# A change to a kernel

A Trainium2 kernel in raw Bass. Each change is traced through the code before it is run; then its result is given, and at the end why.

## The inputs

From the reference program:

~~~python
kernel_name = 'mk_metaformer_d2_conv_nchw128_r4_c515b0'
~~~

The reference program's inputs, by name, type and shape:

~~~text
x: float32 [4, 32, 28, 28]
L0_conv_w_shift1: float32 [32, 32, 1, 1]
L0_conv_w_add1: float32 [32, 32, 1, 1]
L0_conv_bn1_gamma: float32 [32]
L0_conv_bn1_beta: float32 [32]
L0_conv_bn1_mean: float32 [32]
L0_conv_bn1_var: float32 [32]
L0_conv_w_shift2: float32 [32, 32, 3, 3]
L0_conv_w_add2: float32 [32, 32, 3, 3]
L0_conv_bn2_gamma: float32 [32]
L0_conv_bn2_beta: float32 [32]
L0_conv_bn2_mean: float32 [32]
L0_conv_bn2_var: float32 [32]
L0_ffn_ffn_w1: float32 [33, 19, 32, 128]
L0_ffn_ffn_b1: float32 [33, 19, 128]
L0_ffn_ffn_w2: float32 [33, 19, 128, 32]
L0_ffn_ffn_b2: float32 [33, 19, 32]
L0_ffn_wq: float32 [33, 19, 32, 32]
L0_ffn_wk: float32 [33, 19, 32, 32]
L0_ffn_wv: float32 [33, 19, 32, 32]
L0_ffn_wo: float32 [33, 19, 32, 32]
L0_ffn_attn_mask: bool [33, 19]
L0_ffn_ffn_mask: bool [33, 19]
L1_conv_w1: float32 [32, 32, 3, 3]
L1_conv_b1: float32 [32]
L1_conv_w2: float32 [32, 32, 3, 3]
L1_conv_b2: float32 [32]
L1_conv_s_in: float32 [1]
L1_conv_s_a1: float32 [1]
L1_conv_s_a2: float32 [1]
L1_ffn_sigma: float32 [16]
L1_ffn_phi: float32 [1024, 16]
L1_ffn_M_u: float32 [4, 3, 32, 32]
L1_ffn_M_phi_plus: float32 [4, 16, 32, 32]
L1_ffn_M_phi_minus: float32 [4, 16, 32, 32]
L1_ffn_log_weights: float32 [4]
L1_ffn_gumbel: float32 [4]
~~~

## The kernel

This version passes the check below. Parts that the changes do not touch are left out, as marked.

~~~python
from contextlib import ExitStack, contextmanager
import concourse.bass as bass
from concourse import mybir
F32 = mybir.dt.float32
BF16 = mybir.dt.bfloat16
I32 = mybir.dt.int32
U32 = mybir.dt.uint32
U8 = mybir.dt.uint8
ALU = mybir.AluOpType
ACT = mybir.ActivationFunctionType
AX = mybir.AxisListType
ds = bass.ds
P = 128
NIMG, C, SIDE = 4, 32, 28
T = SIDE * SIDE
QU = T // 4
HT = T // 2
HROWS = SIDE // 2
PS_ = SIDE + 2
PADF = 904
NB, NOPS, HID = 33, 19, 128
STEPS = (3, 4, 3)
WARM = dict(inputs=6, means=4, squares=2, deviations=4, choice=8, weights=8, exponentials=2, sums=2, copies=11, evictions=3, relus=4, values=3)
SHORT = 7
OPW = 1024
QT, NQ = 112, 7
NK = 16
NPH = T // 2
QC, Q0 = (4 * QT, 3 * QT), (0, 4 * QT)
PR = 4
ADDS = (5, 4)
ADDED = (0, 5, 9)
LE, LO = NPH + 127, NPH + 128
MAGIC = 12582912.0
SCALE = float(C) ** -0.5
SEGS = [(0, 49, 3), (49, 98, 2), (98, 196, 1), (196, 392, 0)]
PC = dict(g=0, be=2, mu=4, va=6, cb=8, sc=10, lw=13, gu=17, sg=21, n=25)
# ... lines 38 to 44 left out
def on_scalar(c8, cg=0):
    return c8 in (1, 4, 6)
RG = 5
CQ = 8
NG = CQ + 9 * CQ
ON_ACT = [on_scalar(g % CQ) for g in range(NG)]
ACT_UPTO = [sum(ON_ACT[:g]) for g in range(NG + 1)]
DVE_UPTO = [g - a for g, a in enumerate(ACT_UPTO)]
# ... lines 53 to 66 left out
def build(nc, x, par, con, ws1, wa1c, wa1r, ws2, wa2c, wa2r, amt, fmt, fwa, fwb, aw,
          cw1, cw2, phe, pho, mpp, mpm, mu, out):
    with ExitStack() as ctx:
        def sb(name, shape, dt=F32):
            return ctx.enter_context(nc.sbuf_tensor(name, shape, dt))
        def sem(name):
            return ctx.enter_context(nc.semaphore(name))
        PS = ctx.enter_context(nc.psum_tensor("PS", [P, 8, 512], F32))
        X = sb("X", [P, T]); XN = sb("XN", [P, T])
        TMP = sb("TMP", [P, NIMG * PS_ * PS_])
        XC, SQ, SD, RS = (TMP[:, n * T:n * T + T] for n in range(4))
        SDC = sb("SDC", [P, QU]); RSC = sb("RSC", [P, QU]); Y1 = sb("Y1", [P, T])
# ... lines 79 to 81 left out
        pool_ = sb("pool_", [P, 2 * NQ * T + NK * (NPH + 1)])
        RING = pool_[:, 0:RG * NIMG * T].rearrange("p (n b t) -> p n b t", n=RG, b=NIMG)
        arena = pool_[:, 0:2 * NQ * T]
        HO = pool_[:, 2 * NQ * T:].rearrange("p (k t) -> p k t", k=NK)
        HIDT = arena[:, 0:4 * T].rearrange("p (n t) -> p n t", n=8)
        UEV = arena[:, 0:4 * T].rearrange("p (n t) -> p n t", n=8)
        HE = sb("HE", [P, NK, NPH])
        QZ = sb("QZ", [P, 4, T])
        Y1R = QZ
        PAR = sb("PAR", [P, PC["n"]]); CON = sb("CON", [P, CC["n"]])
        WS1 = sb("WS1", [P, P]); DMK = sb("DMK", [P, 1]); CORRN = sb("CORRN", [P, C])
        WA1 = sb("WA1", [P, CQ]); WA1R = sb("WA1R", [P, C])
        WS2 = sb("WS2", [P, 9, P]); WA2 = sb("WA2", [P, 9 * CQ]); WA2R = sb("WA2R", [P, 9 * C])
        BN = sb("BN", [P, 24])
        AMT = sb("AMT", [P, NOPS * NB], U8); FMT = sb("FMT", [P, NOPS * NB], U8)
        AMF = HSUM[:, 0:NOPS * NB]; KEYT = sb("KEYT", [P, NOPS * NB])
        LOOK = sb("LOOK", [P, NOPS * NB]); NEXT = sb("NEXT", [P, NOPS]); CAND = sb("CAND", [P, NOPS]); MX8 = sb("MX8", [P, 8])
        KMAX = sb("KMAX", [P, 1]); PREV = sb("PREV", [P, 1])
        KINT = sb("KINT", [P, 1], I32); PINT = sb("PINT", [P, 1], I32)
        W1R = sb("W1R", [P, HID + 1]); W2S = sb("W2S", [P, C + 1])
        B2C = sb("B2C", [P, 1])
        B1S = W2S[:, C:C + 1]; B2S = W1R[:, HID:HID + 1]
        W4R = sb("W4R", [P, 4, C])
        VT = sb("VT", [P, NIMG, NQ * C])
        TOPS = sb("TOPS", [P, 2 * NQ, NIMG]); REST = sb("REST", [P, NQ, NIMG])
        MB = sb("MB", [P, NQ, P], BF16); MROW = sb("MROW", [P, T], BF16)
        IDB = sb("IDB", [P, QT], BF16); MINUS = sb("MINUS", [P, QT], BF16)
        CEN = sb("CEN", [P, P])
        XS9 = Y1
        UT = WS2[:, 0:8, :]
        KEYS = Y1; QT_ = QZ[:, 0, :]
        NUM = RS; DEN = SD
        PT = arena[:, 0:PR * NIMG * QC[0]].rearrange("p (n b t) -> p n b t", n=PR, b=NIMG)
        ACC = arena[:, PR * NIMG * QC[0]:(PR + 1) * NIMG * QC[0]].rearrange("p (b t) -> p b t", b=NIMG)
        CW1 = sb("CW1", [P, 9 * P]); CW2 = sb("CW2", [P, 9 * P])
        CQ1 = sb("CQ1", [P, 9 * P], BF16); CQ2 = sb("CQ2", [P, 9 * P], BF16)
        XQP = H1P[:, 0:PADF // 2].bitcast(BF16); HQP = H1P[:, PADF // 2:PADF].bitcast(BF16)
        WS1N = CQ2[:, 0:2 * C].bitcast(F32)
        WS2N = CQ1[:, 0:9 * 2 * C].bitcast(F32).rearrange("p (k m) -> p k m", k=9)
        NMG = sb("NMG", [P, 1])
        WMX = sb("WMX", [P, 2]); WRW = sb("WRW", [P, 2]); QS = sb("QS", [P, 24])
        MPP = sb("MPP", [P, 4, P]); MPM = sb("MPM", [P, 4, P]); MSC = sb("MSC", [P, 4, P])
        ASEG = sb("ASEG", [P, 2, 4, P]); MUR = sb("MUR", [P, 4, 96]); MUS = sb("MUS", [P, 4, 96])
        MUL = sb("MUL", [P, 4, C]); ULAG = QZ
        WSM = sb("WSM", [P, 48]); WIX = sb("WIX", [P, 8], U32)
        UPZ = CW1[:, 0:2 + 1024]
        URV = CW2[:, 0:1024]
        def con_(name, w=None, rows=P):
            a = CC[name]
            return CON[0:rows, a:a + (w or P)]
        def par_(name, i=0, w=1):
            return PAR[:, PC[name] + i:PC[name] + i + w]
        def half(ap, h):
            return ap[:, h * HT:(h + 1) * HT]
        def quarter(ap, q):
            return ap[:, q * QU:(q + 1) * QU]
        def rows(ap, h, dh=0, dw=0):
            v = ap[:, 0:PS_ * PS_].rearrange("p (a b) -> p a b", a=PS_)
            return v[:, h * HROWS + dh:h * HROWS + dh + HROWS, dw:dw + SIDE]
        def bank(b, w=HT, rows_=slice(0, P)):
            return PS[rows_, b, 0:w]
        def window(tap):
            v = Y2R.rearrange("p b (r c) -> p b r c", r=PS_)
            return v[:, :, tap // 3:tap // 3 + SIDE, tap % 3:tap % 3 + SIDE]
        def inner(b0, h, n=2):
            v = Y2R.rearrange("p b (r c) -> p b r c", r=PS_)
            return v[:, b0:b0 + n, 1 + h * HROWS:1 + h * HROWS + HROWS, 1:1 + SIDE]
        def grid(ap):
            return ap.rearrange("p (a b) -> p a b", b=SIDE)
        SEL = {True: con_("sel1", 256).rearrange("p (c m) -> p c m", c=CQ),
               False: con_("sel2", 256).rearrange("p (c m) -> p c m", c=CQ)}
        def by_image(src, n, c0=0, w=None):
            return [(slice(32 * b, 32 * b + 32), bass.AP(src.tensor, c0 + 8 * n * b, [[32 * n, 4], [n, 8], [1, w or n]])) for b in range(NIMG)]
        s = {n: sem(n) for n in (
            "sp_woke idle_src corr_in ws_rep x_low_in x_in par_in con_in wa1_in w_a_in sum_in mask_in ws2_in cw_in strip_in mst_in "
            "cen_ready ln_mean ln_cent ln_sq ln_var ln_sd ln_rs ln_bc ln_out con_mean con_head "
            "bn_sd bn_ready bn_chain pads zeroed c1_done y1_ready y1_dve ring_free dve_unit act_unit adder_done "
            "h1_ready c2_done y2_ready s2_done s2_ready xs9_ready xs9_chain h2_ready x1_tmp x1_ready "
            "key_chain key_ready row_done decided "
            "ffn_wa ffn_wb att_w ffn_h1 hid_act hid_dve ffn_out ffn_h bias_kept att_proj keys_done q_done v_proj v_done "
            "sc_done st_done top_step top_split top_rows row_act row_dve exp_done acc_done den_done pv_done num_out den_out att_scaled att_wo att_h "
            "wmx_part wmx_rows wmx_row wmx_bc q_sc q_chain cq_chain cq_done x2_ready q_xin cc_done cv_relu cv_q x3_ready x3_sum "
            "wexp w_fill w_soft u_mixed w_chain sg_ready d_chain d_ready lags_in ut_done ut_ready urv_ready u_done uev_act uev_dve mix_done y_ready stored"
        ).split()}
        ctx.enter_context(nc.allow_non_contiguous_dma("weights' rows are short"))
        block = ctx.enter_context(nc.Block())
        @block.sync
        def _(sp):
            sp.dma_start(half(X, 0), half(x, 0)).then_inc(s["x_in"], 16)
            for q, rows_ in by_image(par, PC["n"], 0, PC["cb"]):
                sp.dma_start(PAR[q, 0:PC["cb"]], rows_).then_inc(s["par_in"], 16)
            sp.dma_start(PAR[:, PC["cb"]:], par[:, PC["cb"]:]).then_inc(s["par_in"], 16)
            sp.dma_start(WS1N, bass.AP(ws1.tensor, 0, [[C * P + C, NIMG], [P, C], [1, C]])).then_inc(s["wa1_in"], 16)
            sp.dma_start(WA1[:, :], bass.AP(wa1c.tensor, 0, [[CQ, 4], [C, C], [1, CQ]])).then_inc(s["wa1_in"], 16)
            for b in range(NIMG):
                for g in range(4):
                    sp.dma_start(WS2N[32 * b + 8 * g:32 * b + 8 * g + 8, :, :],
                                 bass.AP(ws2.tensor, (32 * g + 8 * b) * 9 * P + C * b, [[9 * P, 8], [P, 9], [1, C]])).then_inc(s["ws2_in"], 16)
            for q, rows_ in by_image(con, CC["n"], CC["dmask"], 1):
                sp.dma_start(DMK[q, :], rows_).then_inc(s["sum_in"], 16)
            for q, rows_ in by_image(wa1r, C):
                sp.dma_start(WA1R[q, :], rows_).then_inc(s["sum_in"], 16)
# ... lines 184 to 228 left out
        def _(g):
# ... lines 230 to 253 left out
            g.memset(MINUS[:, :], -1.0).then_inc(s["zeroed"], 1)
            g.tensor_copy(IDB[:, :], con_("ident", QT)).then_inc(s["zeroed"], 1)
            g.tensor_tensor(CEN[:, :], con_("ident"), con_("bones"), ALU.subtract).then_inc(s["cen_ready"], 1)
            g.wait_ge(s["ln_out"], 2)
            edge = Y2R.rearrange("p b (r c) -> p b r c", r=PS_)
# ... lines 259 to 266 left out
        def _(a):
            def norm(k, eps):
                for h in range(2):
                    if k == 0:
                        a.wait_ge(s["ln_cent"], h + 1)
                    else:
                        a.wait_ge(s["ln_mean"], 2 * k + h + 1)
                    a.activation(half(SQ, h), half(XC, h) if k == 0 else bank(h), ACT.Square).then_inc(s["ln_sq"], 1)
                a.wait_ge(s["ln_var"], k + 1)
                a.activation(SDC[:, :], bank(2, QU), ACT.Sqrt, bias=con_(eps, 1)).then_inc(s["ln_sd"], 1)
# ... lines 277 to 288 left out
            for h in range(2):
                a.wait_ge(s["c1_done"], h + 1)
                a.activation(Y1R[:, 0:2, h * HT:h * HT + HT], PS[:, 4 - 4 * h:6 - 4 * h, 0:HT], ACT.Copy).then_inc(s["y1_ready"], 1)
            a.wait_ge(s["y1_ready"], 2)
            a.wait_ge(s["y1_dve"], 2)
# ... lines 294 to 329 left out
                    a.wait_ge(s["ring_free"], g - RG + 1)
                    a.activation(RING[:, g % RG, :, :].rearrange("p b (r c) -> p b r c", r=SIDE), window(n // CQ), ACT.Abs,
                                 bias=WA2[:, n:n + 1], scale=-1.0).then_inc(s["act_unit"], 1)
            a.wait_ge(s["adder_done"], 2)
            for h in range(2):
                a.activation(half(SQ, h), bank(6 + h), ACT.Relu, bias=BN[:, 11:12], scale=BN[:, 9:10]).then_inc(s["h2_ready"], 1)
            norm(1, "eps5")
            a.wait_ge(s["decided"], 1)
            code = a.alloc_register("a_code"); na = a.alloc_register("a_na"); nf = a.alloc_register("a_nf")
            a.load(code, KINT[0:1, 0:1], bass_reorder=False)
            a.reg_mov(code, a.snap(code) & (OPW - 1))
            a.reg_mov(na, 0); a.reg_mov(nf, 0)
            chosen = a.alloc_register("a_chosen")
            a.reg_mov(chosen, 1)
            with active_steps(a, code) as c:
                with a.If((c & 1) > 0):
                    k = a.snap(na, min_val=0, max_val=NB)
                    for h in range(2):
                        a.wait_ge(s["att_proj"], k * 4 + (2 * h + 1))
                        a.activation(half(QT_, h), bank(h), ACT.Copy).then_inc(s["q_done"], 1)
                    a.activation(WSM[:, 44:45], con_("eps6", 1), ACT.Exp)
                    a.wait_ge(s["v_proj"], k + 1)
                    a.activation(VT[0:QT, :, :], PS[0:QT, 4:8, 0:C * NQ], ACT.Copy).then_inc(s["v_done"], 1)
                    a.wait_ge(s["top_rows"], k * 2 + 1)
                    a.activation(MROW[:, 0:QC[0]], bank(6, QC[0]), ACT.Copy).then_inc(s["row_act"], 1)
                    def sums_out(ch):
                        a.wait_ge(s["pv_done"], k * 14 + (NQ * ch + NQ))
                        a.activation(NUM[:, Q0[ch]:Q0[ch] + QC[ch]], bank(6, QC[ch]), ACT.Copy).then_inc(s["num_out"], 1)
                    for st in range(2 * NQ):
                        ch = st // NQ
                        for pair in range(2):
                            u = 2 * st + pair
                            a.wait_ge(s["st_done"], k * 28 + (u + 1))
                            if st >= PR:
                                a.wait_ge(s["pv_done"], k * 14 + (st - PR + 1))
                                was, at = (st - PR) // NQ, (st - PR) % NQ
                                if at <= ADDS[was]:
                                    a.wait_ge(s["acc_done"], k * ADDED[2] + (ADDED[was] + max(at, 1)))
                            a.activation(PT[0:QT, st % PR, 2 * pair:2 * pair + 2, 0:QC[ch]],
                                         PS[0:QT, 2 * (u % 3):2 * (u % 3) + 2, 0:QC[ch]], ACT.Exp, scale=SCALE).then_inc(s["exp_done"], 1)
                        if st == NQ:
                            sums_out(0)
                    sums_out(1)
                    a.wait_ge(s["att_wo"], k * 2 + 1)
                    a.activation(H[:, 0:QC[0]], bank(0, QC[0]), ACT.Copy).then_inc(s["att_h"], 1)
                    a.reg_add(na, na, 1)
                with a.If((c & 2) > 0):
# ... lines 377 to 380 left out
                    for u in range(0, 8, 2):
                        a.wait_ge(s["ffn_h1"], k * 8 + (u + 1))
                        a.activation(HIDT[:, u, :], bank(u), ACT.Relu, bias=B1S).then_inc(s["hid_act"], 1)
                    a.wait_ge(s["bias_kept"], k + 1)
                    for h in range(2):
# ... lines 386 to 415 left out
        def _(v):
            nln = 0
            nb = 1
            def bl(ins):
                nonlocal nb
                nb += 1
                ins.then_inc(s["bn_chain"], 1)
                v.wait_ge(s["bn_chain"], nb)
            def batch_norms():
                v.wait_ge(s["sum_in"], 16 * 12)
                v.tensor_reduce(BN[:, 2:3], WA1R[:, :], AX.X, ALU.add)
                bl(v.tensor_reduce(BN[:, 3:4], WA2R[:, :], AX.X, ALU.add))
                v.wait_ge(s["bn_sd"], 1)
                bl(v.reciprocal(BN[:, 4:6], BN[:, 0:2]))
                bl(v.tensor_tensor(BN[:, 6:8], BN[:, 4:6], par_("g", 0, 2), ALU.mult))
                v.tensor_scalar(BN[:, 8:10], BN[:, 6:8], -1.0, None, ALU.mult)
                v.wait_ge(s["con_in"], 16)
                bl(v.scalar_tensor_tensor(BN[:, 12:14], BN[:, 2:4], DMK[:, 0:1], par_("mu", 0, 2), ALU.mult, ALU.subtract))
                bl(v.tensor_tensor(BN[:, 14:16], BN[:, 12:14], BN[:, 6:8], ALU.mult))
                v.tensor_tensor(BN[:, 10:12], BN[:, 14:16], par_("be", 0, 2), ALU.add).then_inc(s["bn_ready"], 1)
            def norm(k, src, dst, between=None, after=None):
                for h in range(2):
                    if k == 0:
                        v.wait_ge(s["ln_mean"], h + 1)
                        v.tensor_tensor(half(XC, h), half(src, h), bank(h), ALU.subtract).then_inc(s["ln_cent"], 1)
                    else:
                        v.wait_ge(s["ln_sq"], 2 * k + h + 1)
# ... lines 443 to 453 left out
            def wl(ins):
                nonlocal nw
                nw += 1
                ins.then_inc(s["w_chain"], 1)
                v.wait_ge(s["w_chain"], nw)
            def gates():
                v.wait_ge(s["par_in"], 80)
                wl(v.tensor_tensor(WSM[:, 0:4], par_("lw", 0, 4), par_("gu", 0, 4), ALU.add))
                v.tensor_reduce(WSM[:, 13:14], WSM[:, 0:4], AX.X, ALU.max).then_inc(s["bn_chain"], 1)
                v.wait_ge(s["bn_chain"], 1)
                wl(v.tensor_scalar(WSM[:, 4:8], WSM[:, 0:4], WSM[:, 13:14], None, ALU.subtract))
# ... lines 465 to 470 left out
            for h in range(2):
                v.wait_ge(s["c1_done"], h + 1)
                v.tensor_copy(Y1R[:, 2:4, h * HT:h * HT + HT], PS[:, 6 - 4 * h:8 - 4 * h, 0:HT]).then_inc(s["y1_dve"], 1)
            v.wait_ge(s["y1_ready"], 2)
            v.wait_ge(s["y1_dve"], 2)
            v.wait_ge(s["wa1_in"], 32)
            for g in range(CQ):
                if not ON_ACT[g]:
                    if g >= RG:
                        v.wait_ge(s["ring_free"], g - RG + 1)
                    v.tensor_scalar(RING[:, g % RG, :, :], Y1R[:, :, :], WA1[:, g:g + 1], None,
                                    ALU.max).then_inc(s["dve_unit"], 1)
            batch_norms()
            v.wait_ge(s["cw_in"], 32)
            v.tensor_reduce(WMX[:, 0:1], CW1[:, :], AX.X, ALU.max, apply_absolute_value=True).then_inc(s["wmx_part"], 1)
            v.tensor_reduce(WMX[:, 1:2], CW2[:, :], AX.X, ALU.max, apply_absolute_value=True).then_inc(s["wmx_part"], 1)
            b4 = con_("blk4", NB, 1).unsqueeze(1).to_broadcast([1, NOPS, NB])
            kt = KEYT[0:1, :].rearrange("p (o b) -> p o b", o=NOPS)
            lk = LOOK[0:1, :].rearrange("p (o b) -> p o b", o=NOPS)
            def look_ahead():
                v.tensor_tensor(lk, b4, PREV[0:1, :].unsqueeze(2).to_broadcast([1, NOPS, NB]), ALU.is_lt)
                v.drain()
                v.tensor_tensor(lk, lk, kt, ALU.mult)
                v.drain()
                v.tensor_reduce(NEXT[0:1, :], lk, AX.X, ALU.max)
                v.drain()
                v.tensor_tensor(NEXT[0:1, :], NEXT[0:1, :], con_("opw", NOPS, 1), ALU.add)
                v.drain()
            def past():
                v.tensor_single_scalar(PINT[0:1, :], KINT[0:1, :], OPW - 4, ALU.bitwise_and)
                v.drain()
                v.tensor_copy(PREV[0:1, :], PINT[0:1, :])
                v.drain()
# ... lines 504 to 512 left out
            wl(v.tensor_tensor(WSM[:, 32:36], WSM[:, 28:32], WSM[:, 16:20], ALU.subtract))
            v.tensor_tensor(WSM[:, 24:28], WSM[:, 32:36], WSM[:, 16:20], ALU.add).then_inc(s["w_soft"], 1)
            nq = 0
            def ql(ins):
                nonlocal nq
                nq += 1
                ins.then_inc(s["q_chain"], 1)
                v.wait_ge(s["q_chain"], nq)
            def widest():
                v.wait_ge(s["wmx_rows"], 1)
                v.tensor_reduce(WRW[0:1, :], PS[0:1, 0, 0:256].rearrange("p (a b) -> p a b", a=2), AX.X, ALU.max).then_inc(s["wmx_row"], 1)
            def scales():
                v.wait_ge(s["wmx_bc"], 1)
                ql(v.tensor_scalar(QS[:, 0:2], PS[:, 1, 0:2], 1.0 / 127.0, None, ALU.mult))
                v.reciprocal(QS[:, 2:4], QS[:, 0:2]).then_inc(s["q_sc"], 1)
                ql(v.reciprocal(QS[:, 4:7], par_("sc", 0, 3)))
                ql(v.tensor_tensor(QS[:, 8:10], QS[:, 0:2], par_("sc", 0, 2), ALU.mult))
                ql(v.reciprocal(QS[:, 12:14], QS[:, 8:10]))
                ql(v.tensor_tensor(QS[:, 14:16], par_("cb", 0, 2), QS[:, 12:14], ALU.mult))
# ... lines 532 to 534 left out
            def box(step):
                if step == 0:
                    v.wait_ge(s["s2_ready"], 2)
                    v.tensor_tensor(hs, y2[:, :, 0:SIDE], y2[:, :, 1:1 + SIDE], ALU.add).then_inc(s["xs9_chain"], 1)
                else:
                    v.wait_ge(s["xs9_chain"], step)
                if step == 1:
                    v.tensor_tensor(hs, hs, y2[:, :, 2:2 + SIDE], ALU.add).then_inc(s["xs9_chain"], 1)
                if step == 2:
                    v.tensor_tensor(xs, hs[:, 0:SIDE, :], hs[:, 1:1 + SIDE, :], ALU.add).then_inc(s["xs9_chain"], 1)
                if step == 3:
                    v.tensor_tensor(xs, xs, hs[:, 2:2 + SIDE, :], ALU.add).then_inc(s["xs9_ready"], 1)
            nd = 0
            def dl(ins):
                nonlocal nd
                nd += 1
                ins.then_inc(s["d_chain"], 1)
# ... lines 552 to 567 left out
            def u_mixers(i):
                v.wait_ge(s["u_mixed"], i)
                if i == 0:
                    v.tensor_scalar(MUS[:, 0, :], MUR[:, 0, :], WSM[:, 24:25], None, ALU.mult).then_inc(s["u_mixed"], 1)
                else:
                    v.scalar_tensor_tensor(MUS[:, i, :], MUR[:, i, :], WSM[:, 24 + i:25 + i], MUS[:, i - 1, :],
                                           ALU.mult, ALU.add).then_inc(s["u_mixed"], 1)
            def quantised(i, step):
                src = (CW1, CW2)[i]
                if step == 0:
                    v.wait_ge(s["q_sc"], 1)
                    v.tensor_scalar(src[:, :], src[:, :], QS[:, 2 + i:3 + i], -128.0, ALU.mult, ALU.max).then_inc(s["cq_chain"], 1)
                if step == 1:
                    v.wait_ge(s["cq_chain"], 2 * i + 1)
                    v.tensor_scalar(src[:, :], src[:, :], 127.0, MAGIC, ALU.min, ALU.add).then_inc(s["cq_chain"], 1)
            def biases():
                ql(v.tensor_scalar(QS[:, 14:16], QS[:, 14:16], -2.0 ** 31, 2.0 ** 31, ALU.max, ALU.min))
                ql(v.tensor_scalar(QS[:, 16:18], QS[:, 14:16], MAGIC, -MAGIC, ALU.add, ALU.add))
                ql(v.tensor_tensor(QS[:, 18:20], QS[:, 14:16], QS[:, 14:16], ALU.mult))
                ql(v.tensor_scalar(QS[:, 18:20], QS[:, 18:20], 2.0 ** 44, None, ALU.is_lt))
                ql(v.tensor_tensor(QS[:, 16:18], QS[:, 16:18], QS[:, 14:16], ALU.subtract))
                ql(v.tensor_tensor(QS[:, 16:18], QS[:, 16:18], QS[:, 18:20], ALU.mult))
                ql(v.tensor_tensor(QS[:, 16:18], QS[:, 16:18], QS[:, 14:16], ALU.add))
                ql(v.tensor_tensor(QS[:, 10:12], QS[:, 16:18], QS[:, 8:10], ALU.mult))
            v.wait_ge(s["mask_in"], 32)
            nk = 0
            def kl(ins):
                nonlocal nk
                nk += 1
                ins.then_inc(s["key_chain"], 1)
                v.wait_ge(s["key_chain"], nk)
# ... lines 599 to 602 left out
            for c in range(2):
                v.tensor_copy(inner(0, 1, 4)[64 * c:64 * c + 64],
                              PS[64:128, 0:4, 0:HT].rearrange("p b (r c) -> p b r c", r=HROWS)).then_inc(s["y2_ready"], 1)
            v.wait_ge(s["y2_ready"], 4)
            v.wait_ge(s["w_a_in"], 64)
            for n in range(9 * CQ):
# ... lines 609 to 629 left out
                if not ON_ACT[g]:
                    v.wait_ge(s["ring_free"], g - RG + 1)
                    v.tensor_scalar(RING[:, g % RG, :, :].rearrange("p b (r c) -> p b r c", r=SIDE), window(n // CQ),
                                    WA2[:, n:n + 1], None, ALU.max).then_inc(s["dve_unit"], 1)
            kl(v.scalar_tensor_tensor(KEYT[0:1, :], KEYT[0:1, :], 2.0, AMF[0:1, :], ALU.mult, ALU.add))
            kl(v.tensor_scalar(AMF[0:1, :], KEYT[0:1, :], 0.0, None, ALU.is_gt))
            af = AMF[0:1, :].rearrange("p (o b) -> p o b", o=NOPS)
            kl(v.tensor_tensor(af, af, b4, ALU.mult))
            v.tensor_tensor(kt, kt, af, ALU.add).then_inc(s["key_ready"], 1)
            v.memset(PREV[0:1, :], 1e6).then_inc(s["key_ready"], 1)
            v.wait_ge(s["key_ready"], 2)
            look_ahead()
            for h in range(2):
                v.wait_ge(s["h2_ready"], h + 1)
                v.tensor_tensor(half(XC, h), half(SQ, h), half(XN, h), ALU.add).then_inc(s["x1_tmp"], 1)
                v.wait_ge(s["x1_tmp"], h + 1)
                v.scalar_tensor_tensor(half(X1, h), half(XC, h), 0.0, half(X, h), ALU.max, ALU.add).then_inc(s["x1_ready"], 1)
            v.wait_ge(s["x1_ready"], 2)
            norm(1, X1, lambda h: half(H, h))
            def decide(count):
                v.wait_ge(s["row_done"], count)
                row = PS[0:1, 6, 0:NOPS]
                v.tensor_reduce(KMAX[0:1, :], row, AX.X, ALU.max)
                v.drain()
                v.scalar_tensor_tensor(CAND[0:1, :], row, KMAX[0:1, :], NEXT[0:1, :], ALU.is_equal, ALU.mult)
                v.drain()
                v.tensor_reduce(KMAX[0:1, :], CAND[0:1, :], AX.X, ALU.max)
                v.drain()
                v.tensor_copy(KINT[0:1, :], KMAX[0:1, :]).then_inc(s["decided"], 1)
                v.drain()
            def residual():
                v.tensor_tensor(X[:, :], X1[:, :], H[:, :], ALU.add).then_inc(s["x2_ready"], 1)
            decide(1)
            v.wait_ge(s["ffn_h"], 1)
            residual()
            code = v.alloc_register("v_code"); na = v.alloc_register("v_na"); nf = v.alloc_register("v_nf")
            v.wait_ge(s["decided"], 1)
            v.load(code, KINT[0:1, 0:1], bass_reorder=False)
            v.reg_mov(code, v.snap(code) & (OPW - 1))
            chosen = v.alloc_register("v_chosen")
            v.reg_mov(chosen, 1)
            v.reg_mov(na, 0); v.reg_mov(nf, 0)
            with active_steps(v, code) as c:
                past()
                look_ahead()
                with v.If((c & 1) > 0):
                    k = v.snap(na, min_val=0, max_val=NB)
                    for h in range(2):
                        v.wait_ge(s["att_proj"], k * 4 + (2 * h + 2))
                        v.tensor_copy(half(KEYS, h), bank(2 + h)).then_inc(s["keys_done"], 1)
                    for u in range(2 * NQ):
                        v.wait_ge(s["sc_done"], k * 14 + (u + 1))
                        v.tensor_reduce(TOPS[0:QT, u, :], PS[0:QT, 4 - 4 * (u % 2):8 - 4 * (u % 2), 0:HT], AX.X, ALU.max).then_inc(s["top_step"], 1)
                    v.drain()
                    two = TOPS[0:QT, :, :].rearrange("p (j h) b -> p j h b", h=2)
                    part = [MB[0:QT, :, :].rearrange("p j (b r) -> p j b r", b=NIMG)[:, :, :, r] for r in range(3)]
                    v.tensor_tensor(REST[0:QT, :, :], two[:, :, 0, :], two[:, :, 1, :], ALU.max)
                    v.drain()
                    for r in range(2):
                        v.tensor_copy(part[r], REST[0:QT, :, :])
                        v.drain()
                        v.tensor_tensor(REST[0:QT, :, :], REST[0:QT, :, :], part[r], ALU.subtract)
                        v.drain()
                    v.tensor_copy(part[2], REST[0:QT, :, :]).then_inc(s["top_split"], 1)
                    v.wait_ge(s["top_rows"], k * 2 + 2)
                    v.tensor_copy(MROW[:, QC[0]:T], bank(7, QC[1])).then_inc(s["row_dve"], 1)
                    def added(ch, i):
                        st, w = NQ * ch + i, QC[ch]
                        v.wait_ge(s["exp_done"], k * 28 + (2 * st + 2))
                        if i > 1:
                            v.wait_ge(s["acc_done"], k * ADDED[2] + (ADDED[ch] + i - 1))
                        v.tensor_tensor(ACC[0:QT, :, 0:w], PT[0:QT, (st - 1) % PR, :, 0:w] if i == 1 else ACC[0:QT, :, 0:w],
                                        PT[0:QT, st % PR, :, 0:w], ALU.add).then_inc(s["acc_done"], 1)
                    for i in range(1, ADDS[0] + 1):
                        added(0, i)
                    v.wait_ge(s["den_done"], k * 2 + 1)
                    v.tensor_copy(DEN[:, 0:QC[0]], bank(7, QC[0])).then_inc(s["den_out"], 1)
                    v.drain()
                    v.reciprocal(DEN[:, 0:QC[0]], DEN[:, 0:QC[0]])
                    added(1, 1)
                    v.drain()
                    v.wait_ge(s["num_out"], k * 2 + 1)
                    v.tensor_tensor(NUM[:, 0:QC[0]], NUM[:, 0:QC[0]], DEN[:, 0:QC[0]], ALU.mult).then_inc(s["att_scaled"], 1)
                    for i in range(2, ADDS[1] + 1):
                        added(1, i)
                    v.wait_ge(s["den_done"], k * 2 + 2)
                    v.reciprocal(DEN[:, QC[0]:T], bank(7, QC[1]))
                    v.drain()
                    v.wait_ge(s["att_wo"], k * 2 + 2)
                    v.tensor_tensor(H[:, QC[0]:T], DEN[:, QC[0]:T], bank(1, QC[1]), ALU.mult).then_inc(s["att_h"], 1)
                    v.reg_add(na, na, 1)
                with v.If((c & 2) > 0):
# ... lines 722 to 725 left out
                    for u in range(1, 8, 2):
                        v.wait_ge(s["ffn_h1"], k * 8 + (u + 1))
                        v.tensor_scalar(HIDT[:, u, :], bank(u), B1S, 0.0, ALU.add, ALU.max).then_inc(s["hid_dve"], 1)
                    v.reg_add(nf, nf, 1)
                n = v.snap(chosen, min_val=1, max_val=NB)
# ... lines 731 to 737 left out
            def hold(src, recip, low, high, tmp):
                ql(v.tensor_scalar(tmp, src, recip, low, ALU.mult, ALU.max))
                ql(v.tensor_scalar(tmp, tmp, high, MAGIC, ALU.min, ALU.add))
            v.wait_ge(s["pads"], 7)
            for h in range(2):
                v.wait_ge(s["ln_out"], 4 + h + 1)
                hold(half(XN, h), QS[:, 4:5], -128.0, 127.0, half(SD, h))
                v.tensor_scalar(rows(XQP, h, 1, 1), grid(half(SD, h)), -MAGIC, None, ALU.add).then_inc(s["q_xin"], 1)
            for h in range(2):
                v.wait_ge(s["cv_relu"], h + 1)
                hold(half(SQ, h), QS[:, 5:6], 0.0, 255.0, half(XC, h))
                v.tensor_scalar(rows(HQP, h, 1, 1), grid(half(XC, h)), -MAGIC, None, ALU.add).then_inc(s["cv_q"], 1)
            for h in range(2):
                v.wait_ge(s["cv_relu"], 2 + h + 1)
                hold(half(SQ, h), QS[:, 6:7], 0.0, 255.0, half(SD, h))
                v.tensor_scalar(half(RS, h), half(SD, h), -MAGIC, par_("sc", 2), ALU.add, ALU.mult).then_inc(s["x3_ready"], 1)
            def summed():
                v.wait_ge(s["x3_ready"], 2)
                v.tensor_tensor(X1[:, :], X[:, :], RS[:, :], ALU.add).then_inc(s["x3_sum"], 1)
            v.wait_ge(s["zeroed"], 5)
            norm(3, X1, lambda h: UPZ[:, 2 + h * HT:2 + (h + 1) * HT], None, summed)
# ... lines 759 to 769 left out
            for a2 in range(2):
                v.tensor_tensor(y[:, :, a2], x3[:, :, a2], bank(6 + a2), ALU.add).then_inc(s["y_ready"], 1)
        @block.tensor
        def _(t):
            def mm(out_, lhsT, rhs, start=True, stop=True):
                return t.matmul(out_, lhsT, rhs, start=start, stop=stop, skip_group_check=True)
            def keep_warm(n, src=CON, b=3):
                for _ in range(n):
                    mm(bank(b, QU), src[:, 0:P], src[:, 0:QU])
            def bridge(b=3):
                mm(bank(b, 1), con_("ident"), CON[:, 0:1])
            def spread(h, to):
                for q in (2 * h, 2 * h + 1):
                    last = mm(PS[:, to + h, QU * (q % 2):QU * (q % 2) + QU], con_("spread", 512)[:, P * q:P * q + P], RSC[:, :])
                return last
            def norm(k, src, ready=None, summed=None):
                if k == 1:
                    t.wait_ge(s["cen_ready"], 1)
                for h in range(2):
                    if k == 0:
                        t.wait_ge(s["x_low_in" if h else "x_in"], 16)
                    if ready:
                        t.wait_ge(s[ready], h + 1)
# ... lines 793 to 819 left out
            def group(g, fresh=False):
                t.wait_ge(s["dve_unit"], DVE_UPTO[g + 1])
                t.wait_ge(s["act_unit"], ACT_UPTO[g + 1])
                for h in range(2):
                    for b in range(NIMG):
                        last = mm(PS[32 * b:32 * b + 32, 6 + h, 0:HT], SEL[ON_ACT[g]][:, g % CQ, :], half(RING[:, g % RG, b, :], h), fresh, False)
                last.then_inc(s["ring_free"], 1)
# ... lines 827 to 872 left out
            def token_row():
                mm(PS[0:1, 6, 0:32], H[:, 0:1], con_("ident", 32)).then_inc(s["row_done"], 1)
                keep_warm(WARM["choice"])
            token_row()
            t.wait_ge(s["decided"], 1)
            code = t.alloc_register("t_code"); na = t.alloc_register("t_na"); nf = t.alloc_register("t_nf")
            t.load(code, KINT[0:1, 0:1], bass_reorder=False)
            t.reg_mov(code, t.snap(code) & (OPW - 1))
            t.reg_mov(na, 0); t.reg_mov(nf, 0)
            chosen = t.alloc_register("t_chosen")
            t.reg_mov(chosen, 1)
            with active_steps(t, code) as c:
                keep_warm(WARM["weights"])
                with t.If((c & 1) > 0):
                    k, n = t.snap(na, min_val=0, max_val=NB), t.snap(chosen, min_val=1, max_val=NB)
                    t.wait_ge(s["zeroed"], 4)
                    t.wait_ge(s["att_w"], k * 16 + 16)
                    t.wait_ge(s["x2_ready"], n)
                    bridge()
                    for h in range(2):
                        for i in range(2):
                            for b in range(NIMG):
                                q = slice(32 * b, 32 * b + 32)
                                last = mm(bank(2 * i + h, HT, q), W4R[q, i, :], half(H, h)[q])
                            last.then_inc(s["att_proj"], 1)
                    for u in range(2 * NQ):
                        j, h = u // 2, u % 2
                        if u < 2:
                            t.wait_ge(s["q_done"], k * 2 + (u + 1))
                            t.wait_ge(s["keys_done"], k * 2 + (u + 1))
                        else:
                            t.wait_ge(s["top_step"], k * 14 + (u - 1))
                        for b in range(NIMG):
                            q = slice(32 * b, 32 * b + 32)
                            last = mm(PS[0:QT, 4 - 4 * h + b, 0:HT], QT_[q, QT * j:QT * j + QT], half(KEYS, h)[q])
                        last.then_inc(s["sc_done"], 1)
                    t.wait_ge(s["top_step"], k * 14 + (2 * NQ - 1))
                    bridge(4)
                    for j in range(NQ):
                        for b in range(NIMG):
                            q = slice(32 * b, 32 * b + 32)
                            last = mm(PS[0:QT, 4 + b, C * j:C * j + C], H[q, QT * j:QT * j + QT], W4R[q, 2, :])
                    last.then_inc(s["v_proj"], 1)
                    t.wait_ge(s["top_step"], k * 14 + 2 * NQ)
                    bridge(0)
                    keep_warm(WARM["values"], b=0)
                    t.wait_ge(s["v_done"], k + 1)
                    keep_warm(WARM["exponentials"], b=4)
                    t.wait_ge(s["top_split"], k + 1)
                    for j in range(NQ):
                        last = mm(PS[:, 6 + j // 4, QT * (j % 4):QT * (j % 4) + QT], MB[0:QT, j, :], IDB[0:QT, :])
                        if j in (3, 6):
                            last.then_inc(s["top_rows"], 1)
                    def scores(st):
                        ch, i = st // NQ, st % NQ
                        for b in range(NIMG):
                            u = 2 * st + b // 2
                            if u >= 3 and b % 2 == 0:
                                t.wait_ge(s["exp_done"], k * 28 + (u - 2))
                            q = slice(32 * b, 32 * b + 32)
                            mm(PS[0:QT, 2 * (u % 3) + b % 2, 0:QC[ch]], KEYS[q, QT * i:QT * i + QT], QT_[q, Q0[ch]:Q0[ch] + QC[ch]], True, False)
                        if st == 0:
                            t.wait_ge(s["row_act"], k + 1)
                        if st == NQ:
                            t.wait_ge(s["row_dve"], k + 1)
                        for b in range(NIMG):
                            u = 2 * st + b // 2
                            q = slice(32 * b, 32 * b + 32)
                            last = mm(PS[0:QT, 2 * (u % 3) + b % 2, 0:QC[ch]], MINUS[q, :], MROW[q, Q0[ch]:Q0[ch] + QC[ch]], False, True)
                            if b % 2:
                                last.then_inc(s["st_done"], 1)
                    def weigh(st):
                        ch, i = st // NQ, st % NQ
                        if st == 0:
                            t.wait_ge(s["row_dve"], k + 1)
                        if st == NQ:
                            t.wait_ge(s["num_out"], k * 2 + 1)
                            t.wait_ge(s["den_out"], k + 1)
                        t.wait_ge(s["exp_done"], k * 28 + (2 * st + 2))
                        def sums(of, start, stop):
                            for b in range(NIMG):
                                last = mm(bank(7, QC[ch], slice(32 * b, 32 * b + 32)), con_("ones", C, QT), of[0:QT, b, 0:QC[ch]], start, stop)
                            return last
                        if i > ADDS[ch]:
                            sums(PT[:, st % PR, :, :], i == ADDS[ch] + 1, False)
                        if i == NQ - 1:
                            t.wait_ge(s["acc_done"], k * ADDED[2] + ADDED[ch + 1])
                            sums(ACC, False, True).then_inc(s["den_done"], 1)
                        for b in range(NIMG):
                            last = mm(bank(6, QC[ch], slice(32 * b, 32 * b + 32)), VT[0:QT, b, C * i:C * i + C],
                                      PT[0:QT, st % PR, b, 0:QC[ch]], i == 0, i == NQ - 1)
                        last.then_inc(s["pv_done"], 1)
                    for st in range(2 * NQ):
                        scores(st)
                        if st:
                            weigh(st - 1)
                    weigh(2 * NQ - 1)
                    t.wait_ge(s["att_scaled"], k + 1)
                    for ch in range(2):
                        if ch:
                            t.wait_ge(s["num_out"], k * 2 + 2)
                        bridge()
                        for b in range(NIMG):
                            q = slice(32 * b, 32 * b + 32)
                            last = mm(bank(ch, QC[ch], q), W4R[q, 3, :], NUM[q, Q0[ch]:Q0[ch] + QC[ch]])
                        last.then_inc(s["att_wo"], 1)
                    keep_warm(WARM["sums"])
                    t.wait_ge(s["att_h"], k * 2 + 2)
                    t.reg_add(na, na, 1)
                with t.If((c & 2) > 0):
# ... lines 983 to 1009 left out
            for i, (w, src) in enumerate(((CQ1, XQP), (CQ2, HQP))):
                for h in range(2):
                    for tap in range(9):
                        if h == 0 and tap in (0, 6):
                            t.wait_ge(s["cv_q" if i else "q_xin"], tap // 6 + 1)
                        last = mm(grid(bank(4 + h)), w[:, P * tap:P * tap + P], rows(src, h, tap // 3, tap % 3), tap == 0, tap == 8)
                    last.then_inc(s["cc_done"], 1)
# ... lines 1017 to 1022 left out
            def direct(a2):
                for lo, hi, sgm in SEGS:
                    for b in range(NIMG):
                        last = mm(PS[32 * b:32 * b + 32, 6 + a2, lo:hi], MUL[0:96, sgm, :],
                                  ULAG[0:96, b, a2 + 2 * lo:a2 + 2 * hi - 1:2], False, False)
                return last
# ... lines 1029 to 1036 left out
            def filtered(u):
# ... lines 1038 to 1040 left out
                if u >= 6:
                    t.wait_ge(s["uev_act" if u % 2 == 0 else "uev_dve"], (u - 6) // 2 + 1)
                for i in range(4):
                    n = NPH - P * i
# ... lines 1045 to 1053 left out
            def mixed(grp):
                g, a2, odd = grp // 4, (grp // 2) % 2, grp % 2
                t.wait_ge(s["uev_act"], 2 * grp + 2)
                t.wait_ge(s["uev_dve"], 2 * grp + 2)
                for lo, hi, sgm in SEGS:
                    for b in range(4):
                        last = mm(PS[32 * b:32 * b + 32, 6 + a2, lo:hi], ASEG[:, odd, sgm, 32 * g:32 * g + 32],
                                  UEV[:, (4 * grp + b) % 8, lo:hi], grp in (0, 2) and lo == 0, False)
                last.then_inc(s["mix_done"], 1)
# ... lines 1063 to 1103 left out
def _diag(w):
    import numpy as np
    z = np.zeros((NIMG, C, w.shape[1], NIMG, C), w.dtype)
    for b in range(NIMG):
        z[b, :, :, b, :] = w
    return z.reshape(P, w.shape[1], P)
def _layout(i):
# ... lines 1111 to 1113 left out
    co_of_bc = np.tile(np.arange(C), NIMG)
# ... lines 1115 to 1134 left out
    def mst(m):
        return m.reshape(4, 4, 4, C, C).transpose(2, 3, 0, 1, 4).reshape(P, 4, P)
    def conv(w):
        return _diag(w.reshape(C, C, 9).transpose(1, 2, 0)).reshape(P, 9 * P)
    return {
        "x": i["x"].reshape(P, T), "par": par, "con": _constants(),
        "ws1": _diag(i["L0_conv_w_shift1"].reshape(C, 1, C).transpose(2, 1, 0)).reshape(P, P),
        "wa1c": np.tile(i["L0_conv_w_add1"].reshape(C, C).T, (NIMG, 1)),
        "wa1r": i["L0_conv_w_add1"].reshape(C, C)[co_of_r],
        "ws2": ws2r,
        "wa2c": np.tile(wa2.transpose(1, 2, 0).reshape(C, 9 * C), (NIMG, 1)),
# ... lines 1146 to 1155 left out
def kernel(**inputs):
    import numpy as np
    import concourse.bacc as bacc
    from concourse.bass_utils import run_bass_kernel_spmd
    arrays = {k: np.ascontiguousarray(v) for k, v in _layout({k: np.asarray(v) for k, v in inputs.items()}).items()}
    nc = bacc.Bacc("TRN2", target_bir_lowering=False, num_devices=1)
    args = [nc.dram_tensor(f"in_{n}", a.shape, mybir.dt.from_np(a.dtype), kind="ExternalInput").ap() for n, a in arrays.items()]
    out = nc.dram_tensor("out_y", (P, T), F32, kind="ExternalOutput").ap()
    build(nc, *args, out)
    r = run_bass_kernel_spmd(nc, [{f"in_{n}": a for n, a in arrays.items()}], core_ids=[0])
    return r.results[0]["out_y"].reshape(NIMG, C, SIDE, SIDE)
~~~

## The check

Each version is built for the chip and then run in the instruction-level simulator with its race detector on. The run must end, and the outputs must be finite and agree with the reference within bounds. A version can fail by a data race, a semaphore race, a deadlock, NaN or inf, wrong values, a read of memory that it has not written, or a refusal by the build. The simulator fills memory that was never written with NaN and refuses most reads of bytes that still belong to an earlier tile.

## Change 1, to the kernel above

~~~diff
--- before.py
+++ after.py
@@ -103,7 +103,7 @@
         B1S = W2S[:, C:C + 1]; B2S = W1R[:, HID:HID + 1]
         W4R = sb("W4R", [P, 4, C])
         VT = sb("VT", [P, NIMG, NQ * C])
-        TOPS = sb("TOPS", [P, 2 * NQ, NIMG]); REST = sb("REST", [P, NQ, NIMG])
+        TOPS = sb("TOPS", [P, NQ, NIMG]); REST = sb("REST", [P, NQ, NIMG])
         MB = sb("MB", [P, NQ, P], BF16); MROW = sb("MROW", [P, T], BF16)
         IDB = sb("IDB", [P, QT], BF16); MINUS = sb("MINUS", [P, QT], BF16)
         CEN = sb("CEN", [P, P])
@@ -112,6 +112,8 @@
         KEYS = Y1; QT_ = QZ[:, 0, :]
         NUM = RS; DEN = SD
         PT = arena[:, 0:PR * NIMG * QC[0]].rearrange("p (n b t) -> p n b t", n=PR, b=NIMG)
+        RISE = arena[:, 0:2 * NIMG * HT].rearrange("p (n b t) -> p n b t", n=2, b=NIMG)
+        APART = arena[:, 8 * HT:9 * HT]
         ACC = arena[:, PR * NIMG * QC[0]:(PR + 1) * NIMG * QC[0]].rearrange("p (b t) -> p b t", b=NIMG)
         CW1 = sb("CW1", [P, 9 * P]); CW2 = sb("CW2", [P, 9 * P])
         CQ1 = sb("CQ1", [P, 9 * P], BF16); CQ2 = sb("CQ2", [P, 9 * P], BF16)
@@ -159,7 +161,7 @@
             "h1_ready c2_done y2_ready s2_done s2_ready xs9_ready xs9_chain h2_ready x1_tmp x1_ready "
             "key_chain key_ready row_done decided "
             "ffn_wa ffn_wb att_w ffn_h1 hid_act hid_dve ffn_out ffn_h bias_kept att_proj keys_done q_done v_proj v_done "
-            "sc_done st_done top_step top_split top_rows row_act row_dve exp_done acc_done den_done pv_done num_out den_out att_scaled att_wo att_h "
+            "sc_rise sc_done rise_out top_go st_done top_step top_split top_rows row_act row_dve exp_done acc_done den_done pv_done num_out den_out att_scaled att_wo att_h "
             "wmx_part wmx_rows wmx_row wmx_bc q_sc q_chain cq_chain cq_done x2_ready q_xin cc_done cv_relu cv_q x3_ready x3_sum "
             "wexp w_fill w_soft u_mixed w_chain sg_ready d_chain d_ready lags_in ut_done ut_ready urv_ready u_done uev_act uev_dve mix_done y_ready stored"
         ).split()}
@@ -348,6 +350,11 @@
                         a.wait_ge(s["att_proj"], k * 4 + (2 * h + 1))
                         a.activation(half(QT_, h), bank(h), ACT.Copy).then_inc(s["q_done"], 1)
                     a.activation(WSM[:, 44:45], con_("eps6", 1), ACT.Exp)
+                    for j in range(NQ):
+                        a.wait_ge(s["sc_rise"], k * 7 + (j + 1))
+                        if j > 1:
+                            a.wait_ge(s["top_step"], k * 28 + (4 * j - 4))
+                        a.activation(RISE[0:QT, j % 2, :, :], PS[0:QT, 4:8, 0:HT], ACT.Relu).then_inc(s["rise_out"], 1)
                     a.wait_ge(s["v_proj"], k + 1)
                     a.activation(VT[0:QT, :, :], PS[0:QT, 4:8, 0:C * NQ], ACT.Copy).then_inc(s["v_done"], 1)
                     a.wait_ge(s["top_rows"], k * 2 + 1)
@@ -674,21 +681,26 @@
                 look_ahead()
                 with v.If((c & 1) > 0):
                     k = v.snap(na, min_val=0, max_val=NB)
-                    for h in range(2):
-                        v.wait_ge(s["att_proj"], k * 4 + (2 * h + 2))
-                        v.tensor_copy(half(KEYS, h), bank(2 + h)).then_inc(s["keys_done"], 1)
-                    for u in range(2 * NQ):
-                        v.wait_ge(s["sc_done"], k * 14 + (u + 1))
-                        v.tensor_reduce(TOPS[0:QT, u, :], PS[0:QT, 4 - 4 * (u % 2):8 - 4 * (u % 2), 0:HT], AX.X, ALU.max).then_inc(s["top_step"], 1)
+                    v.wait_ge(s["att_proj"], k * 4 + 2)
+                    v.tensor_copy(half(KEYS, 0), bank(2)).then_inc(s["keys_done"], 1)
                     v.drain()
-                    two = TOPS[0:QT, :, :].rearrange("p (j h) b -> p j h b", h=2)
+                    v.wait_ge(s["att_proj"], k * 4 + 4)
+                    v.tensor_tensor(APART, bank(3), half(KEYS, 0), ALU.subtract).then_inc(s["keys_done"], 1)
+                    v.tensor_copy(half(KEYS, 1), bank(3)).then_inc(s["keys_done"], 1)
+                    for j in range(NQ):
+                        v.wait_ge(s["rise_out"], k * 7 + (j + 1))
+                        for b in range(NIMG):
+                            v.wait_ge(s["sc_done"], k * 28 + (4 * j + b + 1))
+                            v.sem_inc(s["top_go"], 1)
+                            v.tensor_tensor_reduce(RISE[0:QT, j % 2, b, :], PS[0:QT, b, 0:HT], RISE[0:QT, j % 2, b, :], 1.0, -3.4e38,
+                                                   ALU.add, ALU.max, TOPS[0:QT, j, b:b + 1]).then_inc(s["top_step"], 1)
+                    v.drain()
                     part = [MB[0:QT, :, :].rearrange("p j (b r) -> p j b r", b=NIMG)[:, :, :, r] for r in range(3)]
-                    v.tensor_tensor(REST[0:QT, :, :], two[:, :, 0, :], two[:, :, 1, :], ALU.max)
-                    v.drain()
                     for r in range(2):
-                        v.tensor_copy(part[r], REST[0:QT, :, :])
+                        left = REST if r else TOPS
+                        v.tensor_copy(part[r], left[0:QT, :, :])
                         v.drain()
-                        v.tensor_tensor(REST[0:QT, :, :], REST[0:QT, :, :], part[r], ALU.subtract)
+                        v.tensor_tensor(REST[0:QT, :, :], left[0:QT, :, :], part[r], ALU.subtract)
                         v.drain()
                     v.tensor_copy(part[2], REST[0:QT, :, :]).then_inc(s["top_split"], 1)
                     v.wait_ge(s["top_rows"], k * 2 + 2)
@@ -895,25 +907,39 @@
                                 q = slice(32 * b, 32 * b + 32)
                                 last = mm(bank(2 * i + h, HT, q), W4R[q, i, :], half(H, h)[q])
                             last.then_inc(s["att_proj"], 1)
-                    for u in range(2 * NQ):
-                        j, h = u // 2, u % 2
-                        if u < 2:
-                            t.wait_ge(s["q_done"], k * 2 + (u + 1))
-                            t.wait_ge(s["keys_done"], k * 2 + (u + 1))
+                    def against(j, b, h):
+                        q = slice(32 * b, 32 * b + 32)
+                        return mm(PS[0:QT, 4 - 4 * h + b, 0:HT], QT_[q, QT * j:QT * j + QT], half(KEYS, 0)[q] if h else APART[q, :])
+                    def rises(j):
+                        if j:
+                            t.wait_ge(s["rise_out"], k * 7 + j)
                         else:
-                            t.wait_ge(s["top_step"], k * 14 + (u - 1))
+                            t.wait_ge(s["q_done"], k * 2 + 1)
+                            t.wait_ge(s["keys_done"], k * 3 + 2)
                         for b in range(NIMG):
-                            q = slice(32 * b, 32 * b + 32)
-                            last = mm(PS[0:QT, 4 - 4 * h + b, 0:HT], QT_[q, QT * j:QT * j + QT], half(KEYS, h)[q])
-                        last.then_inc(s["sc_done"], 1)
-                    t.wait_ge(s["top_step"], k * 14 + (2 * NQ - 1))
-                    bridge(4)
+                            last = against(j, b, 0)
+                        last.then_inc(s["sc_rise"], 1)
+                    def values():
+                        t.wait_ge(s["rise_out"], k * 7 + NQ)
+                        bridge(4)
+                        for j in range(NQ):
+                            for b in range(NIMG):
+                                q = slice(32 * b, 32 * b + 32)
+                                last = mm(PS[0:QT, 4 + b, C * j:C * j + C], H[q, QT * j:QT * j + QT], W4R[q, 2, :])
+                        last.then_inc(s["v_proj"], 1)
+                    rises(0)
                     for j in range(NQ):
+                        if j == 0:
+                            t.wait_ge(s["q_done"], k * 2 + 2)
+                            t.wait_ge(s["keys_done"], k * 3 + 3)
                         for b in range(NIMG):
-                            q = slice(32 * b, 32 * b + 32)
-                            last = mm(PS[0:QT, 4 + b, C * j:C * j + C], H[q, QT * j:QT * j + QT], W4R[q, 2, :])
-                    last.then_inc(s["v_proj"], 1)
-                    t.wait_ge(s["top_step"], k * 14 + 2 * NQ)
+                            if j:
+                                t.wait_ge(s["top_step"], k * 28 + (4 * j - 3 + b))
+                            against(j, b, 1).then_inc(s["sc_done"], 1)
+                            if b == 1 and j < NQ - 1:
+                                rises(j + 1)
+                    values()
+                    t.wait_ge(s["top_step"], k * 28 + 4 * NQ)
                     bridge(0)
                     keep_warm(WARM["values"], b=0)
                     t.wait_ge(s["v_done"], k + 1)
~~~

### Trace

1. The hunks, in order.
   - `TOPS` shrinks from 2·7·4 to 7·4 floats.
   - `RISE` is new: arena floats 0..3136, two slots of 4×392. `APART` is new: arena 3136..3528.
   - Semaphores `sc_rise`, `rise_out` and `top_go` are added.
   - ACT: seven Relu instructions, banks 4..7 into `RISE[.., j % 2]`.
   - DVE: the keys go out as a copy, a subtraction into `APART` and a copy. 28 `tensor_tensor_reduce` on banks 0..3 replace 14 `tensor_reduce`. The split starts from `TOPS`.
   - PE: `against`, `rises` and `values` are new. Counts become 28 per step for `sc_done` and `top_step`, 7 for `sc_rise` and `rise_out`, 3 for `keys_done`.

2. Is the arithmetic still the maximum? `APART` = K1 − K0, where K0 and K1 are the two halves of the keys. Banks 4..7 hold Q·(K1−K0), and ACT takes its Relu. Bank b holds Q·K0. The sum s0 + max(s1−s0, 0) is max(s0, s1), and the max over 392 columns covers all 784 keys. The initial value −3.4e38 is below any score and is a finite fp32. This row maximum is subtracted from the scores in numerator and denominator alike, so rounding in it cancels. The values hold.

3. Keys on DVE. `att_proj` rises 1, 2 for h=0 and 3, 4 for h=1, so `k * 4 + 2` covers bank 2 and `k * 4 + 4` covers bank 3. The subtraction reads `half(KEYS, 0)`, written by the instruction before it; the printed `v.drain()` stands between them. Its other input is bank 3, the only PSUM input, which is within the one-PSUM-input rule for VectorE that the Trainium skill states on its PSUM page. `keys_done` 2 therefore means `APART` is written, and 3 means `half(KEYS, 1)` is written and bank 3 is read out.

4. PE's first trip, k=0. `rises(0)` waits `q_done` 1 and `keys_done` 2, then multiplies `QT_` columns 0..112, inside the first half, by `APART` into banks 4..7. `h` = 0 gives bank 4+b. Before `against(0, b, 1)` come `q_done` 2 and `keys_done` 3. By then ACT has read banks 0 and 1 and DVE banks 2 and 3, so writing 0..3 is free. `rises(1)` follows b=1, after those waits, so tile 3 (columns 336..448, crossing the halves) also finds its `QT_` complete. Row slices `APART[q, :]` and `QT_[q, ..]` start on the same partition; each image's row tile has its own bank.

5. A middle trip, j=3. `against(3, 0, 1)` waits `top_step` 4·3−3+0 = 9, which is tile 2, b=0; for b=3 it is 12. Each is exactly the release of that bank. `rises(4)` waits `rise_out` 4, meaning ACT has read tile 3 out of banks 4..7. DVE's wait for b is `sc_done` 4·3+b+1 = 13..16, matching one increment per matmul. No overwrite of an unread bank arises, and ACT and DVE never share one: ACT holds 4..7 and DVE 0..3 here.

6. `RISE` slots. ACT at j=2 reuses slot 0 and waits `top_step` 4, all of tile 0. At j=6 it waits 20, which is tiles 0..4, so tile 4 is finished with slot 0. DVE reads and overwrites image b in place; both accesses end before the same `top_step` increment. DVE's `rise_out` wait of j+1 orders ACT's write before the read.

7. Could the loop lock? Tile j on DVE needs Relu j. Relu j needs `rises(j)` and tile j−2 finished. `rises(j)` sits after `against(j-1, 1, 1)`, which needs tile j−2, b=1. These chains lead back to an older tile. At j=0 nothing waits on `top_step`; at j=6 `rises` is skipped and `values()` waits `rise_out` 7. No cycle.

8. The second attention step, k=1: bases 28, 28, 7, 7, 3 and 2. Increments per step are 28 for `sc_done`, 28 for `top_step`, 7 for each rise semaphore, 3 for `keys_done` and 2 for `q_done`. All agree. No multiplier of 14 remains on `top_step` or `sc_done`; those left belong to `pv_done`, which is still 14.

9. Do the new arena names collide with older owners? `PT` slot 0 is 0..1792 and slot 1 is 1792..3584, so `RISE` and `APART` lie under both. ACT's first Exp waits `st_done`, which PE increments in `scores(0)` after `top_split`, itself after all 28 reductions and after PE's own `APART` reads. The TensorE page says matmuls complete in program order, so those reads are over. For an earlier attention step, DVE's `PT` reads end at `acc_done`, waited by `weigh`, before PE's later `att_proj`. `HIDT` (0..3136) is read by PE in the feed-forward step; DVE's `APART` and ACT's `RISE` both follow PE's later matmuls through `att_proj` and `sc_rise`. `RING` was likewise PE's operand, ended by `adder_done`. `active_steps` and the rest of the feed-forward branch are left out.

10. The removed waits. `values` formerly waited `top_step` 13, since DVE read banks 4..7; those banks now go to ACT, and `rise_out` 7 covers them. `bridge(0)` and the warm matmuls write bank 0 only after `top_step` 28. `v_done` still stands before bank 4 is reused and before the rows go to banks 6 and 7.

11. `TOPS` and the split. Each reduction writes one column `TOPS[0:QT, j, b:b + 1]`; all 28 are written and the `v.drain()` after the loop precedes the copy. With r=0, `left` is `TOPS` and `REST` is first written; with r=1, `REST` is read after a drain. Shapes 112×7×4 match `part[r]`. `REST` is never read before its write.

12. `top_go` has an increment on every trip and no wait anywhere, so it can neither be met wrongly nor block. As a sequencer increment it would be unsafe as a completion signal, but nothing uses it as one. Legality: `tensor_tensor_reduce` has one PSUM and one SBUF fp32 input, both starting at partition 0, and an SBUF output. ACT reads PSUM and writes SBUF fp32. The builder's signatures are not printed; the argument order is consistent with the intended use. Space shrinks, since the new views lie in `arena`.

13. No fault stands. The riskiest new access is ACT's rewriting of a `RISE` slot that DVE updates in place; `a.wait_ge(s["top_step"], k * 28 + (4 * j - 4))` closes it. The remaining doubt is the builder's acceptance of the new calls. The forecast is a pass.

Verdict before the run: it passes the check (chance of passing: 80 in 100).

### Result

The version passed the check. It also gave the right result on a Trainium2 chip.

## Why change 1 passed

A near version failed with a data race:

~~~text
RaceCondition: Single-core race (core 0)
WRITE(pool_) without proper synchronization with prior op WRITE(pool_) which is DVE instruction #179, but this WRITE is only synchronized with DVE instructions through #178.
Prior Instruction I-1321 : DVE TENSOR_TENSOR_REDUCE_ADD_MAX wait:S[sc_done]>=R[DVE_tmp_1318] out=[dt.float32@pool__set+3136:[[17264, 112], [1, 392]], dt.float32@TOPS_set:[[28, 112], [1, 1]]] in=[dt.float32@PS_set:[[4096, 112], [1, 392]], dt.float32@pool__set:[[17264, 112], [1, 392]], -340000000000000000000000000000000000000, 1] isa_opcode=174 verify=True op_name=TENSOR_TENSOR_REDUCE_ADD_MAX rd1_en=True subdim=0 shape=CustomDveShape.TTSS imm2=0.0 row=1 perf_max=0 stateful=False 
[cut]
~~~

From that version to this one (the hunks that bear on the fault; 5 others are left out):

~~~diff
--- before.py
+++ after.py
@@ -113,7 +113,6 @@
         NUM = RS; DEN = SD
         PT = arena[:, 0:PR * NIMG * QC[0]].rearrange("p (n b t) -> p n b t", n=PR, b=NIMG)
-        LOWER = arena[:, 0:2 * NIMG * HT].rearrange("p (n b t) -> p n b t", n=2, b=NIMG)
-        LARGER = arena[:, 2 * NIMG * HT:2 * NIMG * HT + 2 * HT].rearrange("p (n t) -> p n t", n=2)
-        APART = arena[:, 10 * HT:11 * HT]
+        RISE = arena[:, 0:2 * NIMG * HT].rearrange("p (n b t) -> p n b t", n=2, b=NIMG)
+        APART = arena[:, 8 * HT:9 * HT]
         ACC = arena[:, PR * NIMG * QC[0]:(PR + 1) * NIMG * QC[0]].rearrange("p (b t) -> p b t", b=NIMG)
         CW1 = sb("CW1", [P, 9 * P]); CW2 = sb("CW2", [P, 9 * P])
@@ -353,8 +352,8 @@
                     a.activation(WSM[:, 44:45], con_("eps6", 1), ACT.Exp)
                     for j in range(NQ):
-                        a.wait_ge(s["sc_low"], k * 7 + (j + 1))
+                        a.wait_ge(s["sc_rise"], k * 7 + (j + 1))
                         if j > 1:
                             a.wait_ge(s["top_step"], k * 28 + (4 * j - 4))
-                        a.activation(LOWER[0:QT, j % 2, :, :], PS[0:QT, 4:8, 0:HT], ACT.Relu).then_inc(s["low_out"], 1)
+                        a.activation(RISE[0:QT, j % 2, :, :], PS[0:QT, 4:8, 0:HT], ACT.Relu).then_inc(s["rise_out"], 1)
                     a.wait_ge(s["v_proj"], k + 1)
                     a.activation(VT[0:QT, :, :], PS[0:QT, 4:8, 0:C * NQ], ACT.Copy).then_inc(s["v_done"], 1)
@@ -690,8 +689,9 @@
                     v.tensor_copy(half(KEYS, 1), bank(3)).then_inc(s["keys_done"], 1)
                     for j in range(NQ):
-                        v.wait_ge(s["low_out"], k * 7 + (j + 1))
+                        v.wait_ge(s["rise_out"], k * 7 + (j + 1))
                         for b in range(NIMG):
                             v.wait_ge(s["sc_done"], k * 28 + (4 * j + b + 1))
-                            v.tensor_tensor_reduce(LARGER[0:QT, b % 2, :], PS[0:QT, b, 0:HT], LOWER[0:QT, j % 2, b, :], 1.0, -3.4e38,
+                            v.sem_inc(s["top_go"], 1)
+                            v.tensor_tensor_reduce(RISE[0:QT, j % 2, b, :], PS[0:QT, b, 0:HT], RISE[0:QT, j % 2, b, :], 1.0, -3.4e38,
                                                    ALU.add, ALU.max, TOPS[0:QT, j, b:b + 1]).then_inc(s["top_step"], 1)
                     v.drain()
~~~

The easiest place to break was the reduction's elementwise output. It is scratch, yet each write must be ordered after earlier writes to those bytes.

The near version sent it to `LARGER[0:QT, b % 2, :]`, so a slot was rewritten two reductions later. The message's prior write at `pool__set+3136` is LARGER slot 0 (2·4·392 = 3136). PE's `top_step` wait of 4j−3+b, followed by `sc_done`, orders reduction (j, b) only after (j−1, b), four back. Within tile 0 there is no such wait. The later instruction is cut; likely it is the next reduction on that slot. The message gives the rule: the write was synchronized only through #178, the prior being #179.

Here the output is `RISE[0:QT, j % 2, b, :]`, separate for each b. Its previous users are ACT's Relu for tile j, ordered by `rise_out` j+1, and reduction (j−2, b), ordered through `a.wait_ge(s["top_step"], k * 28 + (4 * j - 4))`: at j=2 the value is 4, at j=6 it is 20, all of tiles 0..4. The in-place read belongs to the same instruction. `v.sem_inc(s["top_go"], 1)` has no waiter, so it orders no memory access between engines; its purpose is not shown.

No printed line reads LARGER, and no chip run of the near version is shown, so whether it would do harm there is not known.

The trace in hindsight. Step 6 decided it: slot reuse behind `top_step` 4 and 20, then `rise_out`, recounts correctly, and step 13 names that same wait. It did not spell out that the four outputs of one tile occupy separate b slices, which is what the near version lacked. Recounted and right: step 1's 3528, step 5's 9, 12 and 13..16, step 9's 1792, 3136 and 3584, and step 10's 13. The result settles step 12's doubt about the builder accepting `tensor_tensor_reduce` and `sem_inc`. Step 9 set aside `active_steps` and the left-out feed-forward lines; the pass agrees with it.

To carry over. When a fused vector reduction also writes an elementwise scratch output, check that each write to a reused slot is ordered by a wait or an explicit drain after the previous write there, even on the same engine and even if nobody reads it; count how many instructions back the existing waits reach.
